# Graph layer: gathered node rows, edge messages, windowed sums by destination

A Trainium2 kernel in raw Bass, and a series of changes to it. Each change is traced through the code, then its result is given.

The kernel first builds `a_table` and `b_table` in DRAM from the normalised node rows, then works through edge groups of three 128-edge tiles in rings of `SLOTS` buffers. For each group the sync engine loads edge rows and a window of `a_table` into `lhs` and `rhs`, and Pool gathers rows of `b_table` through `idx` into `gath`. The tensor engine's `make_z` forms the destination and edge part in PSUM, the vector engine's `add_z` adds it to `gath`, the scalar engine's `rectify` applies ReLU in place, and `make_sums` sums the messages with `onehot` into `ps_sum`. `fold` applies the second weight matrix to four groups at once, and `add_out` adds the result to `out_sb` at a loaded base. Explicit semaphores such as `summed`, `gathered` and `idx_ready` order the engines, with the steady cycles in `Fori` loops and a general path for edges outside their windows.

## The inputs

The reference program's inputs, by name, type and shape:

~~~text
x: float32 [12500, 48]
src: int32 [400000]
dst: int32 [400000]
edge_attr_32: float32 [400000, 32]
L0_gnn_W1: float32 [128, 128]
L0_gnn_b1: float32 [128]
L0_gnn_W2: float32 [128, 48]
L0_gnn_b2: float32 [48]
~~~

## The kernel

This version passes the check below. Parts that the changes do not touch are left out, as marked.

~~~python
from contextlib import ExitStack
import concourse.bass as bass
from concourse import mybir
F32 = mybir.dt.float32
I32 = mybir.dt.int32
F32R = mybir.dt.float32r
ALU = mybir.AluOpType
ACT = mybir.ActivationFunctionType
AX = mybir.AxisListType
ds = bass.ds
P = 128
BANK = 512
TILES = 4
SLOTS = 4
WIN = 48
EPS = 1e-5
PAD_NODE = 64
PERIOD = 16
BLOCKS = 9
RUN_PARTS = (6, 5)
RUN_BLOCKS = (5, 4)
PARTS = sum(RUN_PARTS)
LOW_BITS = 12
SPLIT_BITS = 6
WORD_SHIFT = 12
FIELD_SHIFT = 24
FIELD_MARK = 1 << FIELD_SHIFT + SPLIT_BITS - 1
HT_SLOTS = 4
EARLY = 16
EARLY_A = 32
EARLY_B = 8
EARLY_C = 24
FOLD = 4
LEAD = 4
STEP_TILES = (3, 3)
ROUND = len(STEP_TILES)
ROUND_TILES = sum(STEP_TILES)
LEAD_TILES = LEAD // ROUND * ROUND_TILES
GATHER_TILES = PERIOD // ROUND * ROUND_TILES
CYCLE_TILES = GATHER_TILES + TILES
CYCLES = 58
EXTRA = 14
EXTRA_TILES = EXTRA // ROUND * ROUND_TILES
PAD_TILES = 5
COUNT_PIECES = PERIOD
ALL_TILES = EARLY * TILES + LEAD_TILES + CYCLES * CYCLE_TILES - TILES + EXTRA_TILES
def gnn(nc, x_rows, x_main, x_last, x_t, src_t, src_p, dst_t, dst_n, edge_t, w1, b1, w2, b2, out_t):
# ... lines 48 to 87 left out
    a_table = nc.dram_tensor("a_table", [padded, hidden], F32).ap()
    b_table = nc.dram_tensor("b_table", [padded, hidden], F32).ap()
    dst_row = nc.dram_tensor("dst_row", [P, n_tiles], F32).ap()
    key_row = nc.dram_tensor("key_row", [P, p_cols], F32).ap()
    base_row = nc.dram_tensor("base_row", [1, groups], F32).ap()
    ctx = ExitStack()
    with ctx:
        def sb(name, shape, dt=F32):
            return ctx.enter_context(nc.sbuf_tensor(name, shape, dt))
        def sem(name):
            return ctx.enter_context(nc.semaphore(name))
        nodes = sb("nodes", [P, padded])
        src_sb = sb("src_sb", [P, n_tiles], I32)
        dst_sb = sb("dst_sb", [P, n_tiles], I32)
        dst_rel = sb("dst_rel", [P, n_tiles])
        gath = sb("gath", [P, SLOTS, TILES, hidden])
        lhs = sb("lhs", [k_rows, SLOTS, e_cols])
        rhs = sb("rhs", [k_rows, SLOTS, hidden])
        onehot = sb("onehot", [P, SLOTS, TILES, WIN])
        deg = sb("deg", [WIN, SLOTS])
        deg_diag = sb("deg_diag", [P, 2, FOLD * WIN])
        sums = sb("sums", [P, FOLD * WIN])
        sums_p = sb("sums_p", [P, WIN])
        idx = sb("idx", [P, SLOTS, TILES], I32)
        work = sb("work", [P, node_tiles * feat])
        h_tab = sb("h_tab", [P, BLOCKS * PARTS, words], F32R)
        early_c = sb("early_c", [P, EARLY_C, feat])
        early_stat = sb("early_stat", [P, 5, early_tiles])
        p_hot_sb = sb("p_hot", [P, 2 * chunk_tiles * 2 * feat], F32R)
        early_now = sb("early_now", [P, TILES, feat])
        p_h = sb("p_h", [P, TILES, feat])
        rhs_p = sb("rhs_p", [P, hidden])
        p_b2_deg = sb("p_b2_deg", [P, feat])
# ... lines 121 to 130 left out
        w2_wide = sb("w2_wide", [hidden, P])
        b2_wide = sb("b2_wide", [P, P])
        ident = sb("ident", [P, P])
        ones_col = sb("ones_col", [P, 1])
        iota_gen = sb("iota_gen", [P, gen_cols])
        iota_part = sb("iota_part", [P, 1])
        base_f = sb("base_f", [1, groups])
        base_i = sb("base_i", [1, groups], I32)
        covered = sb("covered", [P, 1])
        counted = sb("counted", [P, COUNT_PIECES])
        flag = sb("flag", [1, 1], I32)
        late_min = sb("late_min", [1, 2])
        settled = sb("settled", [1, 1], I32)
        gen_idx = sb("gen_idx", [P, 2], I32)
        gen_dst = sb("gen_dst", [P, 2])
        gen_rel = sb("gen_rel", [P, gen_k])
        gen_off = sb("gen_off", [P, gen_k])
        gen_msg = sb("gen_msg", [P, feat])
        w2_sb, b2_bc = w2_wide[:, 0:feat], b2_wide[:, 0:feat]
# ... lines 150 to 180 left out
        def part(cols):
            nonlocal at
            at += cols
            assert at <= node_tiles * feat
            return work[:, at - cols:at]
# ... lines 186 to 204 left out
        ps = ctx.enter_context(nc.psum_tensor("ps", [P, 8, BANK], F32))
# ... lines 206 to 228 left out
        rel_ready, wide_ready = sem("rel_ready"), sem("wide_ready")
        first_ready, inside_step = sem("first_ready"), sem("inside_step")
        cov_summed, flag_ready = sem("cov_summed"), sem("flag_ready")
        settled_step, settled_ready = sem("settled_step"), sem("settled_ready")
        stat_step, var_ready, std_ready, rstd_ready = sem("stat_step"), sem("var_ready"), sem("std_ready"), sem("rstd_ready")
        h_ready, h_turned, ht_ready = sem("h_ready"), sem("h_turned"), sem("ht_ready")
        prod_ready, ab_ready = sem("prod_ready"), sem("ab_ready")
        b_stored = [[sem(f"b_stored{k}_{b}") for b in range(2)] for k in range(len(stores))]
        a_stored = [[sem(f"a_stored{k}_{b}") for b in range(2)] for k in range(len(stores))]
        idx_ready, hot_ready, hott_ready = sem("idx_ready"), sem("hot_ready"), sem("hott_ready")
        gathered = [sem(f"gathered{u}") for u in range(SLOTS)]
        loaded = [sem(f"loaded{u}") for u in range(SLOTS)]
        dst_loaded = [sem(f"dst_loaded{u}") for u in range(SLOTS)]
        z_lead, z_added, r_ready = sem("z_lead"), sem("z_added"), sem("r_ready")
        summed, sums_copied, b2_ready = sem("summed"), sem("sums_copied"), sem("b2_ready")
        end_folded, out_added = sem("end_folded"), sem("out_added")
        out_stored = sem("out_stored")
        g_idx_in, g_e_in, g_gathered = sem("g_idx_in"), sem("g_e_in"), sem("g_gathered")
        g_z, g_step, g_r, g_turned, g_rt = sem("g_z"), sem("g_step"), sem("g_r"), sem("g_turned"), sem("g_rt")
        g_prod, g_msg, g_hot, g_sum, g_acc = sem("g_prod"), sem("g_msg"), sem("g_hot"), sem("g_sum"), sem("g_acc")
# ... lines 249 to 254 left out
        p_b2_ready, p_copied = sem("p_b2_ready"), sem("p_copied")
        p_out_added = sem("p_out_added")
        early_in, early_step, early_var = sem("early_in"), sem("early_step"), sem("early_var")
        early_rows = [sem(f"early_rows{q}") for q in range(5)]
        early_std, early_rstd, early_ready = sem("early_std"), sem("early_rstd"), sem("early_ready")
        early_kept = sem("early_kept")
        pack_step, packed, words_kept = sem("pack_step"), sem("packed"), sem("words_kept")
        ident_copied = sem("ident_copied")
        unpack_step, p_unpacked = sem("unpack_step"), sem("p_unpacked")
        waited = sem("waited")
        a_rows = a_table.rearrange("(j p) h -> p j h", p=P)
        b_rows = b_table.rearrange("(j p) h -> p j h", p=P)
        dst_flat = dst_row.rearrange("p t -> (p t)").unsqueeze(0)
        key_flat = key_row.rearrange("p t -> (p t)").unsqueeze(0)
        def group_of(k, it):
            if k < LEAD:
                return EARLY + k
            k -= LEAD
            c = min(k // PERIOD, cycles - 1)
            return EARLY + LEAD + c * (PERIOD + 1) + k - c * PERIOD + it * (PERIOD + 1)
        def step_tiles(k):
            return STEP_TILES[k % ROUND]
        def within(k):
            return k // ROUND * ROUND_TILES + sum(STEP_TILES[0:k % ROUND])
        def tile_of(k, it):
            if k < LEAD:
                return early_tiles + within(k)
            k -= LEAD
            c = min(k // PERIOD, cycles - 1)
            return early_tiles + LEAD_TILES + c * CYCLE_TILES + within(k - c * PERIOD) + it * CYCLE_TILES
        def p_tile(c, it):
            return early_tiles + LEAD_TILES + GATHER_TILES + (c + it) * CYCLE_TILES
# ... lines 287 to 298 left out
        def bases_by_kind(row):
# ... lines 300 to 305 left out
            return ([row[:, 0:a], whole[:, :, PERIOD]] + [lead[:, :, h] for h in range(ROUND)]
                    + [steps[:, :, :, h] for h in range(ROUND)] + [last[:, :, h] for h in range(ROUND)])
        def fills(k, it):
            return k // SLOTS + 1 + PERIOD // SLOTS * it
        def p_group(c, it):
            return EARLY + LEAD + PERIOD + (c + it) * (PERIOD + 1)
        def place_p(c, it):
            return 2 * c + 1 + 2 * it if c < EARLY else c + EARLY + it
        def place_e(c, it):
            return 2 * c + 2 * it
        def step_summed(c, j, it):
            return (c + it) * PERIOD + j + LEAD - 2
        def z_summed(k, it):
            return it * PERIOD + k - 1
        def fold_summed(k, it):
            return it * PERIOD + k // FOLD * FOLD + FOLD + 1
        block = ctx.enter_context(nc.Block())
        @block.sync
        def _(sp):
# ... lines 325 to 335 left out
            sp.dma_start(dst_sb[:], dst_t).then_inc(dst_in, 16)
            sp.dma_start(dst_nat.bitcast(I32), dst_n).then_inc(dst_nat_in, 16)
            sp.dma_start(src_sb[:, early_tiles:n_tiles], src_t[:, early_tiles:n_tiles]).then_inc(src_in, 16)
            sp.dma_start(key_sb[:, 0, 0:p_cols].bitcast(I32), src_p).then_inc(src_in, 16)
            for s in range(SLOTS):
                sp.dma_start(rhs[e_row:k_rows, s, :], w1[2 * feat:2 * feat + edge_feat, :]).then_inc(we_in, 16)
# ... lines 342 to 389 left out
            def load_a(k, it):
                g, u = group_of(k, it), k % SLOTS
                base = sp.value_load(base_i[0:1, ds(g, 1)], min_val=0, max_val=n_nodes - WIN)
                sp.dma_start(rhs[0:WIN, u, :], a_table[ds(base, WIN), :]).then_inc(loaded[u], 16)
# ... lines 394 to 413 left out
            def cycle(c, it, first=False, final=False, more=True):
                for j in range(PERIOD + EXTRA if final else PERIOD):
                    k = LEAD + c * PERIOD + j
                    if k >= SLOTS:
                        load_edges(k, it, False)
                        load_a(k, it)
                    if final and 0 <= j - 8 - EXTRA < pieces:
                        store_front(j - 8 - EXTRA)
                    if j == 0 and 0 < c <= EARLY:
                        load_tail(c - 1 + it, (c - 1 + it) * TILES, step_summed(c - 1, 7, it) if c > 1 else None)
                    if j == (6 if c <= EARLY else 0) and not first:
                        load_tail(p_group(c - 1, it), p_tile(c - 1, it), step_summed(c, 1, it) if c <= EARLY else step_summed(c - 1, 7, it))
                    if j == PERIOD - 2 and more:
                        load_key(c + 1, it)
# ... lines 428 to 450 left out
            with sp.If(outside > 0):
                sp.wait_ge(out_added, fetched)
                sp.wait_ge(p_out_added, items + EARLY)
                def load_tile(t):
                    sp.dma_start(gen_idx[:, 0:1], src_t[:, ds(t, 1)], allow_slow_non_contiguous=True).then_inc(g_idx_in, 16)
                    sp.dma_start(gen_idx[:, 1:2], dst_t[:, ds(t, 1)], allow_slow_non_contiguous=True).then_inc(g_idx_in, 16)
                    sp.dma_start(lhs[e_row:k_rows, 1, 0:P], edge_t[:, ds(t * P, P)]).then_inc(g_e_in, 16)
                load_tile(0)
                with sp.Fori(1, true_tiles) as t:
                    sp.wait_ge(g_acc, t * rounds)
                    sp.sem_inc(waited)
                    load_tile(t)
                sp.wait_ge(g_acc, true_tiles * rounds)
            with sp.Else():
                sp.wait_ge(out_added, fetched)
                sp.wait_ge(p_out_added, items + EARLY)
            sp.dma_start(out_t[:, front:n_nodes], out_sb[:, front:n_nodes]).then_inc(out_stored, 16)
# ... lines 468 to 476 left out
        def _(pool):
            nc.gpsimd.memset(x_sb[:, full, :], 0.0).then_inc(tail_zero, 1)
            nc.gpsimd.memset(ident[:], 0.0).then_inc(ident_zero, 1)
            pool.wait_ge(ident_zero, 1)
            nc.gpsimd.affine_select(out=ident[:], in_=ident[:], compare_op=ALU.not_equal, fill=1.0, base=0,
                                    pattern=[[-1, P]], channel_multiplier=1).then_inc(ident_ready, 1)
            nc.gpsimd.memset(ones_col[:], 1.0).then_inc(ones_ready, 1)
            nc.gpsimd.iota(iota_gen[:, 0:WIN], [[1, WIN]], base=0, channel_multiplier=0,
                           allow_small_or_imprecise_dtypes=True).then_inc(iota_ready, 1)
# ... lines 486 to 489 left out
            nc.gpsimd.iota(part_from[:], [[span, PARTS + 1]], base=0, channel_multiplier=0,
                           allow_small_or_imprecise_dtypes=True).then_inc(iota_ready, 1)
            pool.wait_ge(early_in, 16)
            for q, (rows, first, count) in enumerate(early_parts):
                for t in range(count):
                    pool.indirect_dma_start(rows[:, t, :], None, x_rows, bass.IndirectOffsetOnAxis(
                        ap=src_sb[:, first + t:first + t + 1], axis=0)).then_inc(early_rows[q], 16)
            for k in range(len(stores)):
                pool.wait_ge(b_stored[k][0], 16 * ((chunks + 1) // 2))
                pool.wait_ge(b_stored[k][1], 16 * (chunks // 2))
            def gather_group(k, it):
                s, u = it * PERIOD + k, k % SLOTS
                pool.wait_ge(idx_ready, s + 1)
                pool.sem_inc(waited)
                for t in range(step_tiles(k)):
                    pool.indirect_dma_start(
                        gath[:, u, t, :], None, b_table,
                        bass.IndirectOffsetOnAxis(ap=idx[:, u, t:t + 1], axis=0)).then_inc(gathered[u], 16)
            for k in range(LEAD):
                if k == SLOTS - 1:
                    pool.wait_ge(early_ready, 1)
                gather_group(k, 0)
            with pool.Fori(0, cycles) as it:
                for k in range(LEAD, LEAD + PERIOD):
                    gather_group(k, it)
            for k in range(fetched - EXTRA, fetched):
                gather_group(k, 0)
            nc.gpsimd.iota(iota_gen[:, WIN:gen_cols], [[1, gen_cols - WIN]], base=WIN, channel_multiplier=0,
                           allow_small_or_imprecise_dtypes=True).then_inc(iota_ready, 1)
            nc.gpsimd.iota(gen_off[:], [[gen_cols, gen_k]], base=0, channel_multiplier=0,
                           allow_small_or_imprecise_dtypes=True).then_inc(iota_ready, 1)
            pool.wait_ge(flag_ready, 1)
            outside = pool.value_load(flag[0:1, 0:1], min_val=0, max_val=n_edges)
            with pool.If(outside > 0):
                pool.wait_ge(summed, fetched)
                with pool.Fori(0, true_tiles) as t:
                    pool.wait_ge(g_idx_in, 32 * (t + 1))
                    pool.sem_inc(waited)
                    pool.indirect_dma_start(gen_b, None, b_table, bass.IndirectOffsetOnAxis(
                        ap=gen_idx[:, 0:1], axis=0)).then_inc(g_gathered, 16)
                    pool.indirect_dma_start(gen_a, None, a_table, bass.IndirectOffsetOnAxis(
                        ap=gen_idx[:, 1:2], axis=0)).then_inc(g_gathered, 16)
            with pool.Else():
                pool.nop()
        @block.scalar
        def _(act):
            def root(c):
                act.wait_ge(var_ready, c + 1)
                nc.scalar.activation(stat[:, 3, :], stat[:, 2, :], ACT.Sqrt).then_inc(std_ready, 1)
            def keep_hi(c):
                act.wait_ge(h_ready, c + 1)
                if c >= 2:
                    act.wait_ge(h_turned, (c - 1) * units)
                nc.scalar.copy(h_pair[:, c % 2, :, 0:feat], x_sb[:, c * chunk_tiles:(c + 1) * chunk_tiles, :]).then_inc(hi_ready, 1)
            def keep_words(c):
                part = slice(c * chunk_tiles, (c + 1) * chunk_tiles)
                act.wait_ge(packed, c + 1)
                nc.scalar.copy(h_tab[:, part, 0:feat], x_sb[:, part, :])
                nc.scalar.copy(h_tab[:, part, feat:words], pack_low[c % 2].rearrange("p (j w) -> p j w", w=whole)
                               ).then_inc(words_kept, 1)
            def take_ht(n):
                act.wait_ge(h_turned, n + 1)
                if n >= HT_SLOTS:
                    act.wait_ge(prod_ready, n - HT_SLOTS + 1)
                nc.scalar.copy(h_t[0:2 * feat, n % HT_SLOTS, :], ps_ht[:, n % 2, :]).then_inc(ht_ready, 1)
            def take_ab(c, u):
                act.wait_ge(prod_ready, c * units + u + 1)
# ... lines 557 to 559 left out
                nc.scalar.copy(ab_stage[:, c % 2, 2 * u:2 * u + 2, :, :].rearrange("p j t h -> p j (t h)"),
                               ps_ab[:, (c * units + u) % 4, :, :]).then_inc(ab_ready, 1)
            act.dma_start(src_sb[:, 0:early_tiles], src_t[:, 0:early_tiles]).then_inc(early_in, 16)
            act.wait_ge(ident_ready, 1)
            nc.scalar.copy(ident_r[:], ident[:]).then_inc(ident_copied, 1)
            root(0)
            act.wait_ge(w_in, 80)
            nc.scalar.copy(w_ab[:, 0, :, :], w_raw[:]).then_inc(w_hi_ready, 1)
            keep_hi(0)
            take_ht(0)
            for c in range(chunks):
                for u in range(units):
                    if u == 1 and c + 1 < chunks:
                        root(c + 1)
                    if u == 3 and c + 1 < chunks:
                        keep_hi(c + 1)
                    if c * units + u + 1 < chunks * units:
                        take_ht(c * units + u + 1)
                    take_ab(c, u)
                    if u == units - 2 and c >= 4:
                        keep_words(c - 4)
                    if c == chunks - 1 and u == 0:
                        act.wait_ge(src_in, 32)
                        for s in range(SLOTS):
                            nc.scalar.copy(idx[:, s, 0:step_tiles(s)], src_sb[:, ds(tile_of(s, 0), step_tiles(s))]
                                           ).then_inc(idx_ready, 1)
            act.wait_ge(iota_ready, 4)
            nc.scalar.copy(iota_ps, iota_gen[:, 0:WIN]).then_inc(iota_copied, 1)
            nc.scalar.copy(key_iota_ps, key_iota[:]).then_inc(iota_copied, 1)
            act.wait_ge(w2_in, 32)
            for k in range(len(stores)):
                act.wait_ge(b_stored[k][0], 16 * ((chunks + 1) // 2))
                act.wait_ge(b_stored[k][1], 16 * (chunks // 2))
                act.wait_ge(a_stored[k][0], 16 * ((chunks + 1) // 2))
                act.wait_ge(a_stored[k][1], 16 * (chunks // 2))
            act.wait_ge(rel_ready, kinds)
            act.wait_ge(first_ready, 1)
            def take_idx(k, it):
                s, u, n = it * PERIOD + k, k % SLOTS, step_tiles(k)
                act.wait_ge(summed, s - SLOTS + 1)
                nc.scalar.copy(idx[:, u, 0:n], src_sb[:, ds(tile_of(k, it), n)]).then_inc(idx_ready, 1)
            def weigh_b2(k, it):
                s, u = it * PERIOD + k, k % SLOTS
                act.wait_ge(hott_ready, s + 1)
                if k >= 2 * FOLD:
                    act.wait_ge(summed, fold_summed(k - 2 * FOLD, it))
                act.sem_inc(waited)
                c0 = k % FOLD * WIN
                nc.scalar.activation(deg_diag[0:WIN, k // FOLD % 2, c0:c0 + WIN], ident[0:WIN, 0:WIN], ACT.Copy,
                                     scale=deg[:, u:u + 1]).then_inc(b2_ready, 1)
            def rectify(k, it):
                s, u = it * PERIOD + k, k % SLOTS
                act.wait_ge(z_added, s + 1)
                z = gath[:, u, 0:step_tiles(k), :]
                nc.scalar.activation(z, z, ACT.Relu).then_inc(r_ready, 1)
            def copy_sums(k, it, n=FOLD):
                act.wait_ge(summed, it * PERIOD + k + 1)
                nc.scalar.copy(sums[:, 0:n * WIN], ps_sum[:, 0:n * WIN]).then_inc(sums_copied, 1)
            def copy_sums_tail(k, it):
                act.wait_ge(summed, it * PERIOD + k + 1)
                nc.scalar.copy(sums_p[:], ps_sum_p).then_inc(p_copied, 1)
            def pick(r, c, it):
                n, t, q = c + it, r // 2, r % 2
                act.wait_ge(summed, step_summed(c, 2 * r + 2, it))
                act.wait_ge(p_mask_ready, n + 1)
                if q == 0 and (t >= 2 or c):
                    act.wait_ge(p_h_ready, n * TILES + t - 1)
                act.sem_inc(waited)
                for j in range(RUN_PARTS[q]):
                    at_j = RUN_PARTS[0] * q + j
                    m = nc.scalar.activation(p_sel[:, t % 2, :, at_j], ps_run[:, q, j * words:(j + 1) * words], ACT.Copy,
                                             scale=p_mask[:, at_j, t:t + 1])
                m.then_inc(p_picked, 1)
            def keep_tail_h(place, turned):
                act.wait_ge(p_dst_hot_t, place + 1)
                act.wait_ge(summed, turned)
                nc.scalar.copy(p_lhs[0:feat, :], ps_p[0:feat, :]).then_inc(p_lhs_ready, 1)
            def keep_early(c, it):
                if c:
                    act.wait_ge(summed, step_summed(c - 1, PERIOD - 1, it))
                else:
                    act.wait_ge(early_ready, 3)
                nc.scalar.copy(early_now[:], early_h[:, ds(it * TILES + c * TILES, TILES), :]).then_inc(early_kept, 1)
            def rectify_tail(z_made):
                act.wait_ge(summed, z_made)
                nc.scalar.activation(p_b2_deg[e_row:e_row + WIN, :], b2_bc[e_row:e_row + WIN, :], ACT.Copy,
                                     scale=p_deg[e_row:e_row + WIN, :]).then_inc(p_b2_ready, 1)
                nc.scalar.activation(p_r, ps_p.rearrange("p (t h) -> p t h", t=TILES), ACT.Relu).then_inc(p_r_ready, 1)
            def cycle(c, it, first=False, final=False):
                for j in range(PERIOD + EXTRA if final else PERIOD):
                    k = LEAD + c * PERIOD + j
                    if k >= SLOTS:
                        take_idx(k, it)
                    if k >= 3:
                        weigh_b2(k - 3, it)
                        rectify(k - 3, it)
                    if j == 1 and not first:
                        pick(runs - 1, c - 1, it)
                    if j % 2 and 1 < j < PERIOD and not final:
                        pick((j - 3) // 2, c, it)
                    if (k - 3) % FOLD == FOLD - 1:
                        copy_sums(k - 3, it)
                    if j == 10 and not first:
                        copy_sums_tail(k - 3, it)
                    if j == 4 and 0 < c <= EARLY:
                        copy_sums_tail(k - 3, it)
                    if j == 0 and 0 < c <= EARLY:
                        keep_tail_h(place_e(c - 1, it), step_summed(c - 1, PERIOD - 1, it))
                    if j == 2 and 0 < c <= EARLY:
                        rectify_tail(step_summed(c, 1, it))
                    if j == 6 and not first:
                        keep_tail_h(place_p(c - 1, it), step_summed(c, 5, it))
                    if first and j == 5:
                        act.wait_ge(early_var, 5)
                        nc.scalar.activation(early_stat[:, 3, held:early_tiles], early_stat[:, 2, held:early_tiles], ACT.Sqrt
                                             ).then_inc(early_std, 1)
                    if c == 1 and j == 13:
                        act.wait_ge(early_ready, 4)
                    if j == 13 and c < EARLY:
                        keep_early(c, it)
                    if j == 8 and not first:
                        rectify_tail(step_summed(c, 7, it))
# ... lines 682 to 707 left out
            with act.If(outside > 0):
                with act.Fori(0, true_tiles) as t:
                    act.wait_ge(g_step, 6 * t + 6)
                    nc.scalar.activation(gen_z, gen_z, ACT.Relu).then_inc(g_r, 1)
                    act.wait_ge(g_turned, t + 1)
                    nc.scalar.copy(gen_zt, ps[:, 1, 0:P]).then_inc(g_rt, 1)
            with act.Else():
                act.nop()
        @block.vector
        def _(dve):
# ... lines 718 to 746 left out
            def split_lo(c):
                dve.wait_ge(hi_ready, c + 1)
                nc.vector.tensor_tensor(h_pair[:, c % 2, :, feat:2 * feat], x_sb[:, c * chunk_tiles:(c + 1) * chunk_tiles, :],
                                        h_pair[:, c % 2, :, 0:feat].bitcast(F32), ALU.subtract).then_inc(lo_ready, 1)
# ... lines 751 to 817 left out
            def float_dst():
                dve.wait_ge(dst_nat_in, 16)
                nc.vector.tensor_copy(dst_nat, dst_nat.bitcast(I32)).then_inc(dst_float, 1)
            def split_keys():
                dve.wait_ge(src_in, 32)
# ... lines 823 to 863 left out
            def float_and_split():
                float_dst()
                split_keys()
            def pack_and_early():
                pack_words(0)
                early_stats(0)
# ... lines 870 to 875 left out
            def write_early():
# ... lines 877 to 880 left out
                for rows, first, count in ((early_b, 0, EARLY_B), (early_a, EARLY_B, EARLY_A),
                                           (early_c[:, 0:12, :], EARLY_B + EARLY_A, 12)):
                    part = slice(first, first + count)
                    nc.vector.scalar_tensor_tensor(early_h[:, part, :], rows, 0.0,
                                                   early_stat[:, 4, part].unsqueeze(2).to_broadcast([P, count, feat]),
                                                   ALU.max, ALU.mult).then_inc(early_ready, 1)
            def write_last_early():
                rows, first, count = early_parts[4]
                part = slice(first, first + count)
                dve.wait_ge(early_std, 2)
                nc.vector.reciprocal(early_stat[:, 4, part], early_stat[:, 3, part]).then_inc(early_rstd, 1)
                dve.wait_ge(early_rstd, 2)
                nc.vector.scalar_tensor_tensor(early_h[:, part, :], rows, 0.0,
                                               early_stat[:, 4, part].unsqueeze(2).to_broadcast([P, count, feat]),
                                               ALU.max, ALU.mult).then_inc(early_ready, 1)
            def make_hot(k, it):
                s, u, n = it * PERIOD + k, k % SLOTS, step_tiles(k)
                if k >= SLOTS:
                    dve.wait_ge(summed, s - SLOTS + 1)
                nc.vector.tensor_tensor(
                    onehot[:, u, 0:n, :], iota_ps.unsqueeze(1).to_broadcast([P, n, WIN]),
                    dst_rel[:, ds(tile_of(k, it), n)].unsqueeze(2).to_broadcast([P, n, WIN]),
                    ALU.is_equal).then_inc(hot_ready, 1)
            def make_hot_t(k, it):
                s, g, u = it * PERIOD + k, group_of(k, it), k % SLOTS
                dve.wait_ge(dst_loaded[u], 16 * fills(k, it))
                dve.wait_ge(loaded[u], 32 * fills(k, it))
                if k >= SLOTS:
                    dve.wait_ge(b2_ready, s - SLOTS + 1)
                cols = step_tiles(k) * P
                nc.vector.tensor_scalar(lhs[0:WIN, u, 0:cols], dst_bc[u], first_node[:, ds(g, 1)], None,
                                        ALU.is_equal, ALU.add, accum_out=deg[:, u:u + 1]).then_inc(hott_ready, 1)
            def add_z(k, it):
                s, u = it * PERIOD + k, k % SLOTS
                if k < 3:
                    dve.wait_ge(z_lead, k + 1)
                else:
                    dve.wait_ge(summed, z_summed(k, it))
                n = step_tiles(k)
                dve.wait_ge(gathered[u], 16 * n * fills(k, it))
                z = gath[:, u, 0:n, :].rearrange("p t h -> p (t h)")
                nc.vector.tensor_tensor(z, ps_z[:, k % 2, 0:n * P], z, ALU.add).then_inc(z_added, 1)
            def add_out(k, it, after_p=None):
                bases = [dve.value_load(base_i[0:1, ds(group_of(k - 1 + h, it), 1)], min_val=0, max_val=n_nodes - WIN)
                         for h in range(2)]
                if k == fetched - 1:
                    dve.wait_ge(end_folded, 1)
                else:
                    dve.wait_ge(summed, fold_summed(k, it))
                if after_p is not None:
                    dve.wait_ge(p_out_added, after_p + 1)
                for h in range(2):
                    if k > 1 or h:
                        dve.wait_ge(out_added, it * PERIOD + k - 1 + h)
                    c0 = (k - 1 + h) % FOLD * WIN
                    at_out = ps_end if k // FOLD == (fetched - 1) // FOLD else ps_out
                    nc.vector.tensor_tensor(out_sb[:, ds(bases[h], WIN)], at_out[0:feat, c0:c0 + WIN],
                                            out_sb[:, ds(bases[h], WIN)], ALU.add).then_inc(out_added, 1)
            def key_hot(t, c, it):
                n = c + it
                if t == 0:
                    dve.wait_ge(p_key_in, 16 * (n + 1))
                if t >= 2 or c:
                    dve.wait_ge(summed, step_summed(c, 4 * t - 4, it))
                else:
                    dve.wait_ge(h_turned, chunks * units)
# ... lines 947 to 968 left out
            def unpack_words(c, it):
# ... lines 970 to 973 left out
                if c:
                    dve.wait_ge(summed, step_summed(c, 5, it))
                    dve.wait_ge(p_unpacked, 2 * n)
                nc.vector.tensor_scalar(p_low, shared, WORD_SHIFT, (1 << LOW_BITS) - 1, ALU.logical_shift_right,
# ... lines 978 to 991 left out
            def dst_hot_tail(tile, sums_before):
                if sums_before is not None:
                    dve.wait_ge(summed, sums_before)
                nc.vector.tensor_tensor(
                    p_onehot, iota_ps.unsqueeze(1).to_broadcast([P, TILES, WIN]),
                    dst_rel[:, ds(tile, TILES)].unsqueeze(2).to_broadcast([P, TILES, WIN]),
                    ALU.is_equal).then_inc(p_dst_hot, 1)
            def dst_hot_t_tail(g, place, z_before):
                dve.wait_ge(p_dst_in, 16 * (place + 1))
                dve.wait_ge(p_loaded, 48 * (place + 1))
                if z_before is not None:
                    dve.wait_ge(summed, z_before)
                    dve.wait_ge(p_b2_ready, place)
                nc.vector.tensor_scalar(p_lhs[e_row:e_row + WIN, :], p_dst_bc, first_node[:, ds(g, 1)], None,
# ... lines 1006 to 1013 left out
            def cycle(c, it, first=False, final=False, more=True):
                for j in range(PERIOD + EXTRA if final else PERIOD):
                    k = LEAD + c * PERIOD + j
                    if k >= 3:
                        add_z(k - 3, it)
                    if j == 4 and not first:
                        sum_picked(3, c - 1, it)
                        unpack_words(c - 1, it)
                    if j == 5 and not first:
                        dst_hot_t_tail(p_group(c - 1, it), place_p(c - 1, it), step_summed(c, 1, it) if c <= EARLY else step_summed(c - 1, 7, it))
                    if j in (3, 7, 11) and not final:
                        key_hot((j + 1) // 4, c, it)
                    if j in (6, 10, 14) and not final:
                        sum_picked((j - 6) // 4, c, it)
                    if j == 0 and 0 < c <= EARLY:
                        dst_hot_tail((c - 1 + it) * TILES, step_summed(c - 1, 9, it) if c > 1 else None)
                    if j == 6 and not first:
                        dst_hot_tail(p_tile(c - 1, it), step_summed(c, 3, it) if c <= EARLY else step_summed(c - 1, 9, it))
                    if j == PERIOD - 1 and more:
                        key_hot(0, c + 1, it)
                    make_hot(k, it)
                    make_hot_t(k, it)
                    ends_e = 0 < c <= EARLY
                    if k % FOLD == 0 and k >= 2 * FOLD:
                        if k == 2 * FOLD:
                            dve.wait_ge(xt_in, 64)
                        add_out(k - 7, it)
                    if k % FOLD == 1 and k >= 2 * FOLD:
                        after = None
                        if not first and j == 13:
                            after = place_p(c - 1, it)
                        if ends_e and j == 9:
                            after = place_e(c - 1, it)
                        add_out(k - 6, it, after)
                    if j == 12 and not first:
                        add_out_tail(p_group(c - 1, it), step_summed(c, 11, it), it, k - 7)
                    if j == 8 and ends_e:
                        add_out_tail(c - 1 + it, step_summed(c, 7, it), it, k - 7)
                    if j == PERIOD - 1 and c < EARLY:
                        dst_hot_t_tail(c + it, place_e(c, it), None if first else step_summed(c, 7, it))
                    if j == 2 and not final:
                        part_masks(c, it)
                    if first and j == 4:
                        early_stats(4)
                    if first and j == 6:
                        write_last_early()
                    if c == EARLY:
                        count_inside(j)
                    if c == cycles - 2 and j == 0:
                        sum_inside()
                    if final and j == 4:
                        set_flags()
# ... lines 1066 to 1103 left out
            with dve.If(outside > 0):
                dve.wait_ge(iota_ready, 6)
                with dve.Fori(0, true_tiles) as t:
# ... lines 1107 to 1127 left out
                    dve.wait_ge(g_step, 6 * t + 6)
                    dve.sem_inc(waited)
                    with dve.Fori(0, rounds) as r:
                        k = t * rounds + r
# ... lines 1132 to 1144 left out
        def _(pe):
            def turn_h(n):
# ... lines 1147 to 1150 left out
                for j in range(2):
                    mm = nc.tensor.matmul(ps_ht[:, n % 2, j * P:(j + 1) * P],
                                          h_pair[:, n // units % 2, 2 * (n % units) + j, :], ident_r[:],
                                          start=True, stop=True)
                mm.then_inc(h_turned, 1)
            def products(n):
                pe.wait_ge(ht_ready, n + 1)
                if n >= 4:
                    pe.wait_ge(ab_ready, n - 3)
                for j in range(2):
                    for w in range(2):
                        mm = nc.tensor.matmul(ps_ab[:, n % 4, j, :],
                                              h_t[:, n % HT_SLOTS, j * P:(j + 1) * P],
                                              w_ab[:, w, :, :].rearrange("p t h -> p (t h)"), start=(w == 0), stop=(w == 1))
                mm.then_inc(prod_ready, 1)
            pe.wait_ge(pads_zero, 2)
            pe.wait_ge(ident_copied, 1)
# ... lines 1168 to 1178 left out
            def make_z(k, it):
                s, u = it * PERIOD + k, k % SLOTS
                pe.wait_ge(hott_ready, s + 1)
                if k >= 2:
                    pe.wait_ge(z_added, s - 1)
                for t in range(step_tiles(k)):
                    mm = nc.tensor.matmul(ps_z[:, k % 2, t * P:(t + 1) * P], lhs[:, u, t * P:(t + 1) * P],
                                          rhs[:, u, :], start=True, stop=True)
                if k < 3:
                    mm.then_inc(z_lead, 1)
            def make_sums(k, it):
                s, u = it * PERIOD + k, k % SLOTS
                pe.wait_ge(r_ready, s + 1)
                for t in range(step_tiles(k)):
                    mm = nc.tensor.matmul(ps_sum[:, k % FOLD * WIN:(k % FOLD + 1) * WIN], gath[:, u, t, :], onehot[:, u, t, :],
                                          start=(t == 0), stop=(t == step_tiles(k) - 1))
                mm.then_inc(summed, 1)
            def fold(k, it, n=FOLD):
                to = ps_end if k == fetched - 1 else ps_out
                pe.wait_ge(sums_copied, it * (PERIOD // FOLD) + k // FOLD + 1)
                nc.tensor.matmul(to[:, 0:n * WIN], w2_wide[:], sums[:, 0:n * WIN], start=True, stop=False)
                mm = nc.tensor.matmul(to[:, 0:n * WIN], b2_wide[:], deg_diag[:, k // FOLD % 2, 0:n * WIN],
                                      start=False, stop=True)
                if k == fetched - 1:
                    mm.then_inc(end_folded, 1)
            def run_p(r, h, c, it):
                n, t, q = c + it, r // 2, r % 2
# ... lines 1206 to 1213 left out
            def turn_p(c, it):
                pe.wait_ge(p_unpacked, 2 * (c + it + 1))
                pe.sem_inc(waited)
                for t in range(TILES):
                    nc.tensor.transpose(ps_p[0:feat, t * P:(t + 1) * P], p_h[:, t, :], ident[:])
            def turn_e(c, it):
                pe.wait_ge(early_kept, c + it + 1)
                pe.sem_inc(waited)
                for t in range(TILES):
                    nc.tensor.transpose(ps_p[0:feat, t * P:(t + 1) * P], early_now[:, t, :], ident[:])
# ... lines 1224 to 1239 left out
            def count_all():
                pe.wait_ge(inside_step, 2 * COUNT_PIECES + 1)
                pe.wait_ge(p_picked, items * runs)
                nc.tensor.matmul(ps_cov, covered[:], ones_col[:], start=True, stop=True).then_inc(cov_summed, 1)
            def cycle(c, it, first=False, final=False):
                ends_e = 0 < c <= EARLY
                for j in range(PERIOD + EXTRA if final else PERIOD):
                    k = LEAD + c * PERIOD + j
                    make_z(k - 1, it)
                    if k % FOLD == FOLD - 1:
                        fold(k - FOLD, it)
                    if j == 3 and ends_e:
                        make_sums_tail(place_e(c - 1, it))
                    if j == 5 and not first:
                        turn_p(c - 1, it)
                    if j == 1 and ends_e:
                        make_z_tail(place_e(c - 1, it))
                    if j == 7 and not first:
                        make_z_tail(place_p(c - 1, it))
                    if j == 9 and not first:
                        make_sums_tail(place_p(c - 1, it))
                    if j == PERIOD - 1 and c < EARLY:
                        turn_e(c, it)
                    if j == 11 and not first:
                        fold_tail(place_p(c - 1, it))
                    if j == 7 and ends_e:
                        fold_tail(place_e(c - 1, it))
                    make_sums(k - 3, it)
                    if not final:
                        run_p(j // 2, j % 2, c, it)
                    if final and j == 2:
                        count_all()
# ... lines 1272 to 1320 left out
_INS = ["x_rows", "x_main", "x_last", "x_t", "src_t", "src_p", "dst_t", "dst_n", "edge_t", "w1", "b1", "w2", "b2"]
# ... lines 1322 to 1336 left out
def kernel(x, src, dst, edge_attr_32, L0_gnn_W1, L0_gnn_b1, L0_gnn_W2, L0_gnn_b2):
# ... lines 1338 to 1343 left out
    for name, a in zip(_INS, given):
        arrays[f"in_{name}"] = a
        args.append(nc.dram_tensor(f"in_{name}", a.shape, mybir.dt.from_np(a.dtype), kind="ExternalInput").ap())
    out = nc.dram_tensor("out_t", given[3].shape, F32, kind="ExternalOutput").ap()
# ... lines 1348 to 1351 left out
~~~

## The check

Each version is built for the chip and then run in the instruction-level simulator with its race detector on. The run must end, and the outputs must be finite and agree with the reference within bounds. A version can fail by a data race (a PSUM bank conflict among them), a semaphore race, a deadlock, NaN or inf, wrong values, a read of memory that it has not written, or a refusal by the build. The simulator fills memory that was never written with NaN and refuses most reads of bytes that still belong to an earlier tile.

## Change 1, to the kernel above

~~~diff
--- before.py
+++ after.py
@@ -34,6 +34,8 @@
 LEAD = 4
 STEP_TILES = (3, 3)
 ROUND = len(STEP_TILES)
+IDX_SLOTS = 2 * SLOTS
+IDX_AHEAD = 3
 ROUND_TILES = sum(STEP_TILES)
 LEAD_TILES = LEAD // ROUND * ROUND_TILES
 GATHER_TILES = PERIOD // ROUND * ROUND_TILES
@@ -103,12 +105,12 @@
         gath = sb("gath", [P, SLOTS, TILES, hidden])
         lhs = sb("lhs", [k_rows, SLOTS, e_cols])
         rhs = sb("rhs", [k_rows, SLOTS, hidden])
-        onehot = sb("onehot", [P, SLOTS, TILES, WIN])
+        onehot = sb("onehot", [P, IDX_SLOTS, STEP_TILES[0], WIN])
         deg = sb("deg", [WIN, SLOTS])
         deg_diag = sb("deg_diag", [P, 2, FOLD * WIN])
         sums = sb("sums", [P, FOLD * WIN])
         sums_p = sb("sums_p", [P, WIN])
-        idx = sb("idx", [P, SLOTS, TILES], I32)
+        idx = sb("idx", [P, IDX_SLOTS, STEP_TILES[0]], I32)
         work = sb("work", [P, node_tiles * feat])
         h_tab = sb("h_tab", [P, BLOCKS * PARTS, words], F32R)
         early_c = sb("early_c", [P, EARLY_C, feat])
@@ -137,6 +139,7 @@
         base_f = sb("base_f", [1, groups])
         base_i = sb("base_i", [1, groups], I32)
         covered = sb("covered", [P, 1])
+        spacer = sb("spacer", [P, IDX_SLOTS, STEP_TILES[0]])
         counted = sb("counted", [P, COUNT_PIECES])
         flag = sb("flag", [1, 1], I32)
         late_min = sb("late_min", [1, 2])
@@ -261,7 +264,7 @@
         pack_step, packed, words_kept = sem("pack_step"), sem("packed"), sem("words_kept")
         ident_copied = sem("ident_copied")
         unpack_step, p_unpacked = sem("unpack_step"), sem("p_unpacked")
-        waited = sem("waited")
+        waited, spaced = sem("waited"), sem("spaced")
         a_rows = a_table.rearrange("(j p) h -> p j h", p=P)
         b_rows = b_table.rearrange("(j p) h -> p j h", p=P)
         dst_flat = dst_row.rearrange("p t -> (p t)").unsqueeze(0)
@@ -498,13 +501,18 @@
                 pool.wait_ge(b_stored[k][0], 16 * ((chunks + 1) // 2))
                 pool.wait_ge(b_stored[k][1], 16 * (chunks // 2))
             def gather_group(k, it):
-                s, u = it * PERIOD + k, k % SLOTS
+                s, u, v = it * PERIOD + k, k % SLOTS, k % IDX_SLOTS
                 pool.wait_ge(idx_ready, s + 1)
+                if k >= SLOTS:
+                    pool.wait_ge(summed, s - SLOTS + 1)
+                if k >= IDX_SLOTS:
+                    pool.wait_ge(spaced, STEP_TILES[0] * (s - IDX_SLOTS + 1))
                 pool.sem_inc(waited)
                 for t in range(step_tiles(k)):
+                    nc.gpsimd.memset(spacer[:, v, t:t + 1], 0.0).then_inc(spaced, 1)
                     pool.indirect_dma_start(
                         gath[:, u, t, :], None, b_table,
-                        bass.IndirectOffsetOnAxis(ap=idx[:, u, t:t + 1], axis=0)).then_inc(gathered[u], 16)
+                        bass.IndirectOffsetOnAxis(ap=idx[:, v, t:t + 1], axis=0)).then_inc(gathered[u], 16)
             for k in range(LEAD):
                 if k == SLOTS - 1:
                     pool.wait_ge(early_ready, 1)
@@ -580,7 +588,7 @@
                         keep_words(c - 4)
                     if c == chunks - 1 and u == 0:
                         act.wait_ge(src_in, 32)
-                        for s in range(SLOTS):
+                        for s in range(LEAD + IDX_AHEAD):
                             nc.scalar.copy(idx[:, s, 0:step_tiles(s)], src_sb[:, ds(tile_of(s, 0), step_tiles(s))]
                                            ).then_inc(idx_ready, 1)
             act.wait_ge(iota_ready, 4)
@@ -595,8 +603,9 @@
             act.wait_ge(rel_ready, kinds)
             act.wait_ge(first_ready, 1)
             def take_idx(k, it):
-                s, u, n = it * PERIOD + k, k % SLOTS, step_tiles(k)
-                act.wait_ge(summed, s - SLOTS + 1)
+                s, u, n = it * PERIOD + k, k % IDX_SLOTS, step_tiles(k)
+                if k >= IDX_SLOTS:
+                    act.wait_ge(summed, s - IDX_SLOTS + 1)
                 nc.scalar.copy(idx[:, u, 0:n], src_sb[:, ds(tile_of(k, it), n)]).then_inc(idx_ready, 1)
             def weigh_b2(k, it):
                 s, u = it * PERIOD + k, k % SLOTS
@@ -648,11 +657,11 @@
             def cycle(c, it, first=False, final=False):
                 for j in range(PERIOD + EXTRA if final else PERIOD):
                     k = LEAD + c * PERIOD + j
-                    if k >= SLOTS:
-                        take_idx(k, it)
                     if k >= 3:
                         weigh_b2(k - 3, it)
                         rectify(k - 3, it)
+                    if k + IDX_AHEAD < fetched:
+                        take_idx(k + IDX_AHEAD, it)
                     if j == 1 and not first:
                         pick(runs - 1, c - 1, it)
                     if j % 2 and 1 < j < PERIOD and not final:
@@ -894,9 +903,9 @@
                                                early_stat[:, 4, part].unsqueeze(2).to_broadcast([P, count, feat]),
                                                ALU.max, ALU.mult).then_inc(early_ready, 1)
             def make_hot(k, it):
-                s, u, n = it * PERIOD + k, k % SLOTS, step_tiles(k)
-                if k >= SLOTS:
-                    dve.wait_ge(summed, s - SLOTS + 1)
+                s, u, n = it * PERIOD + k, k % IDX_SLOTS, step_tiles(k)
+                if k >= IDX_SLOTS:
+                    dve.wait_ge(summed, s - IDX_SLOTS + 1)
                 nc.vector.tensor_tensor(
                     onehot[:, u, 0:n, :], iota_ps.unsqueeze(1).to_broadcast([P, n, WIN]),
                     dst_rel[:, ds(tile_of(k, it), n)].unsqueeze(2).to_broadcast([P, n, WIN]),
@@ -906,6 +915,7 @@
                 dve.wait_ge(dst_loaded[u], 16 * fills(k, it))
                 dve.wait_ge(loaded[u], 32 * fills(k, it))
                 if k >= SLOTS:
+                    dve.wait_ge(summed, z_summed(k - SLOTS, it) if k >= SLOTS + 3 else 1)
                     dve.wait_ge(b2_ready, s - SLOTS + 1)
                 cols = step_tiles(k) * P
                 nc.vector.tensor_scalar(lhs[0:WIN, u, 0:cols], dst_bc[u], first_node[:, ds(g, 1)], None,
@@ -1190,7 +1200,7 @@
                 s, u = it * PERIOD + k, k % SLOTS
                 pe.wait_ge(r_ready, s + 1)
                 for t in range(step_tiles(k)):
-                    mm = nc.tensor.matmul(ps_sum[:, k % FOLD * WIN:(k % FOLD + 1) * WIN], gath[:, u, t, :], onehot[:, u, t, :],
+                    mm = nc.tensor.matmul(ps_sum[:, k % FOLD * WIN:(k % FOLD + 1) * WIN], gath[:, u, t, :], onehot[:, k % IDX_SLOTS, t, :],
                                           start=(t == 0), stop=(t == step_tiles(k) - 1))
                 mm.then_inc(summed, 1)
             def fold(k, it, n=FOLD):
~~~

The change gives idx and onehot eight slots, has take_idx run three groups ahead, moves a wait on summed into gather_group, and puts a counted memset of spacer before each gather. Two things are to be checked: whether every memset of a spacer slot is ordered after the earlier memset of that slot, and whether make_hot_t overwrites a slot of lhs only after make_z has read it.

Each group adds three to `spaced`, and `spacer` has eight slots, `v = k % IDX_SLOTS`. The wait on `spaced` stands under `if k >= IDX_SLOTS`, a test on `k`, and in every turn of `pool.Fori(0, cycles)` `k` runs from 4 to 19. In turn 1, `k = 4` is group 20 and rewrites slot 4, last written by group 12. The last wait before it, at `k = 19`, asked for 3 * 12 = 36, which covers groups 0 to 11; group 12 needs 39. `summed >= 17` shows that gathers landed, not that a memset completed.

So the two writes at slot 4, `t = 0`, are unordered, a data race. A chip would not be harmed: both write zero, and by the Trainium skill's GPSIMD page each Q7 core finishes its share before the next instruction.

`make_hot_t(k)` follows `add_z(k - 3)` on the vector queue, which waits for `z_lead` 2 and 3 at `k = 4` and 5, then for `summed >= z_summed(k - 3, it)`. All stand behind `make_z(k - 4)`, so `lhs` is safe.

Verdict: it fails with a data race.

Result: the version failed with a data race.

~~~text
RaceCondition: Single-core race (core 0)
WRITE(spacer) without proper synchronization with prior op WRITE(spacer) which is Pool instruction #150, but this WRITE is only synchronized with Pool instructions through #148.
Prior Instruction I-3951 :  PL Memset out=[dt.float32@spacer_set+12:[[24, 128], [1, 1]]] mode=Const constant=0  update:S[spaced]++1
Current Instruction I-3794 :  PL Memset out=[dt.float32@spacer_set+12:[[24, 128], [1, 1]]] mode=Const constant=0  update:S[spaced]++1
~~~

## Change 2, to the kernel above

~~~diff
--- before.py
+++ after.py
@@ -34,6 +34,8 @@
 LEAD = 4
 STEP_TILES = (3, 3)
 ROUND = len(STEP_TILES)
+IDX_SLOTS = 2 * SLOTS
+IDX_AHEAD = 3
 ROUND_TILES = sum(STEP_TILES)
 LEAD_TILES = LEAD // ROUND * ROUND_TILES
 GATHER_TILES = PERIOD // ROUND * ROUND_TILES
@@ -103,12 +105,12 @@
         gath = sb("gath", [P, SLOTS, TILES, hidden])
         lhs = sb("lhs", [k_rows, SLOTS, e_cols])
         rhs = sb("rhs", [k_rows, SLOTS, hidden])
-        onehot = sb("onehot", [P, SLOTS, TILES, WIN])
+        onehot = sb("onehot", [P, IDX_SLOTS, STEP_TILES[0], WIN])
         deg = sb("deg", [WIN, SLOTS])
         deg_diag = sb("deg_diag", [P, 2, FOLD * WIN])
         sums = sb("sums", [P, FOLD * WIN])
         sums_p = sb("sums_p", [P, WIN])
-        idx = sb("idx", [P, SLOTS, TILES], I32)
+        idx = sb("idx", [P, IDX_SLOTS, STEP_TILES[0]], I32)
         work = sb("work", [P, node_tiles * feat])
         h_tab = sb("h_tab", [P, BLOCKS * PARTS, words], F32R)
         early_c = sb("early_c", [P, EARLY_C, feat])
@@ -137,6 +139,7 @@
         base_f = sb("base_f", [1, groups])
         base_i = sb("base_i", [1, groups], I32)
         covered = sb("covered", [P, 1])
+        spacer = sb("spacer", [P, IDX_SLOTS, STEP_TILES[0]])
         counted = sb("counted", [P, COUNT_PIECES])
         flag = sb("flag", [1, 1], I32)
         late_min = sb("late_min", [1, 2])
@@ -261,7 +264,7 @@
         pack_step, packed, words_kept = sem("pack_step"), sem("packed"), sem("words_kept")
         ident_copied = sem("ident_copied")
         unpack_step, p_unpacked = sem("unpack_step"), sem("p_unpacked")
-        waited = sem("waited")
+        waited, spaced = sem("waited"), sem("spaced")
         a_rows = a_table.rearrange("(j p) h -> p j h", p=P)
         b_rows = b_table.rearrange("(j p) h -> p j h", p=P)
         dst_flat = dst_row.rearrange("p t -> (p t)").unsqueeze(0)
@@ -498,13 +501,17 @@
                 pool.wait_ge(b_stored[k][0], 16 * ((chunks + 1) // 2))
                 pool.wait_ge(b_stored[k][1], 16 * (chunks // 2))
             def gather_group(k, it):
-                s, u = it * PERIOD + k, k % SLOTS
+                s, u, v = it * PERIOD + k, k % SLOTS, k % IDX_SLOTS
                 pool.wait_ge(idx_ready, s + 1)
+                if k >= SLOTS:
+                    pool.wait_ge(summed, s - SLOTS + 1)
+                    pool.wait_ge(spaced, STEP_TILES[0] * (it * PERIOD + max(k - IDX_SLOTS + 1, 1)))
                 pool.sem_inc(waited)
                 for t in range(step_tiles(k)):
+                    nc.gpsimd.memset(spacer[:, v, t:t + 1], 0.0).then_inc(spaced, 1)
                     pool.indirect_dma_start(
                         gath[:, u, t, :], None, b_table,
-                        bass.IndirectOffsetOnAxis(ap=idx[:, u, t:t + 1], axis=0)).then_inc(gathered[u], 16)
+                        bass.IndirectOffsetOnAxis(ap=idx[:, v, t:t + 1], axis=0)).then_inc(gathered[u], 16)
             for k in range(LEAD):
                 if k == SLOTS - 1:
                     pool.wait_ge(early_ready, 1)
@@ -580,7 +587,7 @@
                         keep_words(c - 4)
                     if c == chunks - 1 and u == 0:
                         act.wait_ge(src_in, 32)
-                        for s in range(SLOTS):
+                        for s in range(LEAD + IDX_AHEAD):
                             nc.scalar.copy(idx[:, s, 0:step_tiles(s)], src_sb[:, ds(tile_of(s, 0), step_tiles(s))]
                                            ).then_inc(idx_ready, 1)
             act.wait_ge(iota_ready, 4)
@@ -595,8 +602,9 @@
             act.wait_ge(rel_ready, kinds)
             act.wait_ge(first_ready, 1)
             def take_idx(k, it):
-                s, u, n = it * PERIOD + k, k % SLOTS, step_tiles(k)
-                act.wait_ge(summed, s - SLOTS + 1)
+                s, u, n = it * PERIOD + k, k % IDX_SLOTS, step_tiles(k)
+                if k >= IDX_SLOTS:
+                    act.wait_ge(summed, s - IDX_SLOTS + 1)
                 nc.scalar.copy(idx[:, u, 0:n], src_sb[:, ds(tile_of(k, it), n)]).then_inc(idx_ready, 1)
             def weigh_b2(k, it):
                 s, u = it * PERIOD + k, k % SLOTS
@@ -648,11 +656,11 @@
             def cycle(c, it, first=False, final=False):
                 for j in range(PERIOD + EXTRA if final else PERIOD):
                     k = LEAD + c * PERIOD + j
-                    if k >= SLOTS:
-                        take_idx(k, it)
                     if k >= 3:
                         weigh_b2(k - 3, it)
                         rectify(k - 3, it)
+                    if k + IDX_AHEAD < fetched:
+                        take_idx(k + IDX_AHEAD, it)
                     if j == 1 and not first:
                         pick(runs - 1, c - 1, it)
                     if j % 2 and 1 < j < PERIOD and not final:
@@ -894,9 +902,9 @@
                                                early_stat[:, 4, part].unsqueeze(2).to_broadcast([P, count, feat]),
                                                ALU.max, ALU.mult).then_inc(early_ready, 1)
             def make_hot(k, it):
-                s, u, n = it * PERIOD + k, k % SLOTS, step_tiles(k)
-                if k >= SLOTS:
-                    dve.wait_ge(summed, s - SLOTS + 1)
+                s, u, n = it * PERIOD + k, k % IDX_SLOTS, step_tiles(k)
+                if k >= IDX_SLOTS:
+                    dve.wait_ge(summed, s - IDX_SLOTS + 1)
                 nc.vector.tensor_tensor(
                     onehot[:, u, 0:n, :], iota_ps.unsqueeze(1).to_broadcast([P, n, WIN]),
                     dst_rel[:, ds(tile_of(k, it), n)].unsqueeze(2).to_broadcast([P, n, WIN]),
@@ -906,6 +914,7 @@
                 dve.wait_ge(dst_loaded[u], 16 * fills(k, it))
                 dve.wait_ge(loaded[u], 32 * fills(k, it))
                 if k >= SLOTS:
+                    dve.wait_ge(summed, z_summed(k - SLOTS, it) if k >= SLOTS + 3 else 1)
                     dve.wait_ge(b2_ready, s - SLOTS + 1)
                 cols = step_tiles(k) * P
                 nc.vector.tensor_scalar(lhs[0:WIN, u, 0:cols], dst_bc[u], first_node[:, ds(g, 1)], None,
@@ -1190,7 +1199,7 @@
                 s, u = it * PERIOD + k, k % SLOTS
                 pe.wait_ge(r_ready, s + 1)
                 for t in range(step_tiles(k)):
-                    mm = nc.tensor.matmul(ps_sum[:, k % FOLD * WIN:(k % FOLD + 1) * WIN], gath[:, u, t, :], onehot[:, u, t, :],
+                    mm = nc.tensor.matmul(ps_sum[:, k % FOLD * WIN:(k % FOLD + 1) * WIN], gath[:, u, t, :], onehot[:, k % IDX_SLOTS, t, :],
                                           start=(t == 0), stop=(t == step_tiles(k) - 1))
                 mm.then_inc(summed, 1)
             def fold(k, it, n=FOLD):
~~~

The change gives idx and onehot eight slots, runs take_idx three groups ahead, and adds to gather_group a wait on summed and memsets of spacer, with a wait on spaced from group SLOTS on. Two things are to be checked: whether the count of spaced covers the earlier memset of each reused spacer slot, and whether make_hot_t overwrites lhs only after make_z has read that slot.

Each group makes three memsets that add one each to `spaced`, and slot `v = k % 8` was last written eight groups before, so group `s` needs 3 * (s - 7). For `k >= 8` the wait is 3 * (16 * it + k - 7), exactly that. For `k` = 4 to 7, `max` gives 1: in turn 1 the count is 51, against 39 needed at `k = 4` and 48 at `k = 7`. In turn 0 those slots are fresh. Before group 20 Pool has issued 60 memsets, so 51 is reachable. Each Q7 core works in order, so a count stands for the first memsets issued.

`make_hot_t` waits for `summed >= z_summed(k - SLOTS, it)`, which is s - 5, so `make_sums(k - 6)` is finished. The tensor engine issues `make_z(k - 4)` before it in the same step, and by the Trainium skill's TensorE page matmuls complete in program order. For `k` = 4, 5 and 6 `add_z(k - 3)`, earlier in the step, has waited for `z_lead` 2, `z_lead` 3 and `summed` 2, all behind `make_z(k - 4)`. `lhs` is overwritten only after its read.

Verdict: it passes the check.

Result: the version passed the check.

## Change 3, on top of change 2

~~~diff
--- before.py
+++ after.py
@@ -139,7 +139,6 @@
         base_f = sb("base_f", [1, groups])
         base_i = sb("base_i", [1, groups], I32)
         covered = sb("covered", [P, 1])
-        spacer = sb("spacer", [P, IDX_SLOTS, STEP_TILES[0]])
         counted = sb("counted", [P, COUNT_PIECES])
         flag = sb("flag", [1, 1], I32)
         late_min = sb("late_min", [1, 2])
@@ -264,7 +263,7 @@
         pack_step, packed, words_kept = sem("pack_step"), sem("packed"), sem("words_kept")
         ident_copied = sem("ident_copied")
         unpack_step, p_unpacked = sem("unpack_step"), sem("p_unpacked")
-        waited, spaced = sem("waited"), sem("spaced")
+        waited = sem("waited")
         a_rows = a_table.rearrange("(j p) h -> p j h", p=P)
         b_rows = b_table.rearrange("(j p) h -> p j h", p=P)
         dst_flat = dst_row.rearrange("p t -> (p t)").unsqueeze(0)
@@ -505,10 +504,8 @@
                 pool.wait_ge(idx_ready, s + 1)
                 if k >= SLOTS:
                     pool.wait_ge(summed, s - SLOTS + 1)
-                    pool.wait_ge(spaced, STEP_TILES[0] * (it * PERIOD + max(k - IDX_SLOTS + 1, 1)))
                 pool.sem_inc(waited)
                 for t in range(step_tiles(k)):
-                    nc.gpsimd.memset(spacer[:, v, t:t + 1], 0.0).then_inc(spaced, 1)
                     pool.indirect_dma_start(
                         gath[:, u, t, :], None, b_table,
                         bass.IndirectOffsetOnAxis(ap=idx[:, v, t:t + 1], axis=0)).then_inc(gathered[u], 16)
~~~

The change removes the spacer buffer, its memsets and the spaced semaphore, so that gather_group issues its gathers after the waits on idx_ready and summed alone. Two things are to be checked: whether the wait on summed alone keeps a gather from overwriting a gath slot still in use, and whether idx slots stay ordered between take_idx and the gathers without spaced.

`gath[:, u, t, :]` has `u = k % SLOTS`, so group `s` reuses the slot of group `s - 4`. That slot is changed in place by `add_z` and `rectify` and last read by `make_sums`, which waits for `r_ready` and raises `summed` once, on its last matmul. `gather_group` waits for `summed >= s - 3` for every `k >= 4`, and the loop's `k` runs from 4 to 19, so no turn skips it. Matmuls complete in program order, so that count covers group `s - 4`, and every user of the slot is done.

`idx` has eight slots. The scalar engine fills groups 0 to 6 before the loop, `range(LEAD + IDX_AHEAD)`, and `take_idx(k + IDX_AHEAD, it)` continues with group 7 at `k = 4`. Its queue is strict FIFO, so `idx_ready >= s + 1` means groups 0 to `s` are copied. Group 7 meets a fresh slot. From group 8 on `take_idx` waits for `summed >= s - 7`: group `s - 8` is summed, and its `add_z` had waited for all 48 counts of `gathered`, so its indices were read. `spaced` had ordered only the memsets, which are gone.

Verdict: it passes the check.

Result: the version passed the check.
